# A change to a kernel

A Trainium2 kernel in raw Bass. Each change is traced through the code before it is run; then its result is given, and at the end why.

## The inputs

From the reference program:

~~~python
kernel_name = 'mk_perceiver_d1_seqx_r4_2d76fa'
~~~

The reference program's inputs, by name, type and shape:

~~~text
x: float32 [64, 32, 256]
ctx_1024: float32 [64, 257, 256]
L0_xattn_w_q: float32 [256, 1024]
L0_xattn_w_k: float32 [256, 1024]
L0_xattn_w_v: float32 [256, 1024]
L0_xattn_w_o: float32 [1024, 256]
L0_attn_Wq: float32 [256, 256]
L0_attn_Wk: float32 [256, 256]
L0_attn_Wv: float32 [256, 256]
L0_attn_Wo: float32 [256, 256]
L0_attn_bo: float32 [256]
L0_ffn_w_gate: float32 [704, 256]
L0_ffn_w_up: float32 [704, 256]
L0_ffn_w_down: float32 [256, 704]
~~~

## The kernel

This version passes the check below. Parts that the changes do not touch are left out, as marked.

~~~python
from contextlib import ExitStack
import concourse.bass as bass
from concourse import mybir
P = 128
ALU = mybir.AluOpType
ACT = mybir.ActivationFunctionType
F32 = mybir.dt.float32
U32 = mybir.dt.uint32
AX_X = mybir.AxisListType.X
LN_EPS = 1e-5
MASK_ADD = -10000.0
NEG_HUGE = -3.0e38
# ... lines 13 to 16 left out
QBLK = 16
class Chain:
    def __init__(self, eng, sem, per_tile):
        self.eng, self.sem, self.per_tile = eng, sem, per_tile
    def begin(self, tile):
        self.base, self.n = tile * self.per_tile, 0
    def __call__(self, ins):
        self.n += 1
        assert self.n <= self.per_tile
        ins.then_inc(self.sem, 1)
        self.eng.wait_ge(self.sem, self.base + self.n)
    def end(self):
        assert self.n == self.per_tile, (self.n, self.per_tile)
def perceiver_layer(nc, x, ctx_1024, xw_q, xw_k, xw_v, xw_o, sw_q, sw_k, sw_v, sw_o, sb_o,
                    w_gate, w_up, w_down, out):
    B, SQ, D = x.shape
    SK = ctx_1024.shape[1]
    XI = xw_q.shape[1]
    F = w_gate.shape[0]
    H = 16
    XD, SD = XI // H, D // H
    N = B * SQ
    T = N // P
    BT = P // SQ
    KD = D // P
    XP = XI // P
    FC = -(-F // P)
    FR = F - (FC - 1) * P
    NB, FB = D // QBLK, F // QBLK
# ... lines 46 to 49 left out
    with ExitStack() as ctx:
        def sb(name, shape, dt=F32):
            return ctx.enter_context(nc.sbuf_tensor(name, shape, dt))
        def sem(name):
            return ctx.enter_context(nc.semaphore(name))
        bank = [ctx.enter_context(nc.psum_tensor(f"bank{i}", [P, 512], F32)) for i in range(4)]
        bank45 = ctx.enter_context(nc.psum_tensor("bank45", [P, 2, 512], F32))
# ... lines 57 to 60 left out
        ident = sb("ident", [P, P])
# ... lines 62 to 67 left out
        wgT = sb("wgT", [P, KD, F])
        wuT = sb("wuT", [P, KD, F])
        wdT = sb("wdT", [P, FC, D])
        neg_half = sb("neg_half", [P, T])
# ... lines 72 to 74 left out
        xall = sb("xall", [P, T, D])
        NBLK = 2 * FC * NB + KD * FB
        WB = -(-NBLK // T)
        WS = WB * QBLK
        w_raw = sb("w_raw", [P, T * WS])
        needs_all_keys = sb("needs_all_keys", [P, 1], mybir.dt.int32)
        w_gate_at, w_up_at, w_down_at = 0, FC * D, 2 * FC * D
        SLAB = BT * SK * D // P
        with ExitStack() as st1:
            def psb(name, shape, dt=F32):
                return st1.enter_context(nc.sbuf_tensor("x_" + name, shape, dt))
            crows = psb("first_keys", [P, T, D])
            stats, mv = psb("ln_stats", [P, T, 6]), psb("ln_mv", [P, T, 2])
            ve, rstd = psb("ln_ve", [P, T]), psb("ln_rstd", [P, T])
# ... lines 89 to 136 left out
            with nc.Block() as block:
                @block.sync
                def _(sp):
# ... lines 140 to 144 left out
                    def load_weight(dst, w, done):
                        sp.dma_start(dst[:], w.rearrange("(c p) n -> p c n", p=P)).then_inc(done, 16)
# ... lines 147 to 153 left out
                    for at, w in ((w_gate_at, w_gate), (w_up_at, w_up)):
                        dst = w_raw[:, at:at + FC * D].rearrange("p (c d) -> p c d", c=FC)
                        sp.dma_start(dst[:, 0:FC - 1, :],
                                     w[0:(FC - 1) * P, :].rearrange("(c p) d -> p c d", p=P)).then_inc(s_w, 16)
                        sp.dma_start(dst[0:FR, FC - 1, :], w[(FC - 1) * P:F, :]).then_inc(s_w, 16)
                    sp.dma_start(w_raw[:, w_down_at:w_down_at + KD * F].rearrange("p (c f) -> p c f", c=KD),
                                 w_down.rearrange("(c p) f -> p c f", p=P)).then_inc(s_w, 16)
                    for dst, w in ((swq, sw_q), (swk, sw_k), (swv, sw_v), (swo, sw_o)):
                        sp.dma_start(dst[:], w.rearrange("(c p) n -> p c n", p=P)).then_inc(s_load, 16)
# ... lines 163 to 169 left out
                def _(pool):
                    def masks():
# ... lines 172 to 174 left out
                        for g in range(HG):
                            rows = slice(g * SQ, (g + 1) * SQ)
# ... lines 177 to 181 left out
                        pool.sem_inc(s_const_ready, 1)
                    def blanks():
# ... lines 184 to 186 left out
                        nc.gpsimd.memset(w_raw[:], 0.0).then_inc(s_zeroed, 1)
# ... lines 188 to 190 left out
                        for g in range(HG):
                            rows = slice(g * SQ, (g + 1) * SQ)
# ... lines 193 to 205 left out
                    for part, (t0, t1) in enumerate(((0, T0), (T0, T))):
                        pool.wait_ge(s_ve, part + 1)
                        nc.gpsimd.tensor_tensor(rstd[:, t0:t1], ve[:, t0:t1], neg_half[:, t0:t1],
                                                ALU.pow).then_inc(s_rstd, 1)
# ... lines 210 to 215 left out
                    pool.sem_inc(s_topsall, 1)
                @block.tensor
                def _(pe):
# ... lines 219 to 251 left out
                    def project_v(t):
                        for half in range(2):
                            for k in range(KD):
                                last = nc.tensor.matmul(bank45[:, half, :], xcT[:, KD + k, :],
                                                        xwv[:, k, half * 512:(half + 1) * 512],
                                                        start=(k == 0), stop=(k == KD - 1))
                        last.then_inc(s_v, 1)
# ... lines 259 to 308 left out
                def _(act):
                    def turned(src):
                        return src.rearrange("p (k n) -> p k n", n=P)
                    def copy_xc(t):
                        act.wait_ge(s_t, t + 1)
                        nc.scalar.copy(xcT[:], turned(bank[1][:])).then_inc(s_tc, 1)
                    def copy_q(t):
                        act.wait_ge(s_q, t + 1)
                        nc.scalar.copy(qT[:].rearrange("p (a j) n -> p a (j n)", a=2), bank67[:]).then_inc(s_qc, 1)
# ... lines 318 to 320 left out
                    def copy_v(t):
                        act.wait_ge(s_v, t + 1)
                        nc.scalar.copy(v[:].rearrange("p (a n) -> p a n", a=2), bank45[:]).then_inc(s_vc, 1)
                    def copy_o(t):
                        act.wait_ge(s_o, t + 1)
                        nc.scalar.copy(oT[:].rearrange("p (a j) n -> p a (j n)", a=2), bank45[:]).then_inc(s_oc, 1)
# ... lines 327 to 339 left out
                def _(dve):
                    def tile_of(buf, t):
                        return buf[:, bass.ds(t, 1), :].rearrange("p o d -> p (o d)")
                    def normalise(t):
                        nc.vector.tensor_scalar(xn[:], tile_of(xall, t), mv[:, bass.ds(t, 1), 0:1].rearrange(
                            "p o e -> p (o e)"), rstd[:, bass.ds(t, 1)], ALU.subtract, ALU.mult)
                        nc.vector.tensor_copy(c_now[:], tile_of(crows, t)).then_inc(s_xn, 1)
                    def spread_k(t):
                        dve.wait_ge(s_k, t + 1)
                        for a in range(2):
                            for i in range(2):
                                rows = slice(i * XD, (i + 1) * XD)
                                last = nc.vector.tensor_copy(
                                    kb[rows, 4 * a:4 * a + 4, :, i, :].rearrange("p j b k -> p (j b) k"),
                                    bank[2 + a][rows, :].rearrange("p (n k) -> p n k", k=SQ))
                        last.then_inc(s_kc, 1)
                    def softmax_shift(t):
# ... lines 357 to 362 left out
                        nc.vector.tensor_tensor(pr[:], pr[:], pm[:].unsqueeze(2).to_broadcast([P, H, SQ]),
                                                ALU.subtract).then_inc(s_sh, 1)
# ... lines 365 to 372 left out
                    def softmax_divide(t):
# ... lines 374 to 378 left out
                        for b in range(BT):
                            rows = slice(b * SQ, (b + 1) * SQ)
                            step(nc.vector.transpose(pT[rows, :, rows], pr[rows, :, :]))
                        dve.sem_inc(s_p, 1)
# ... lines 383 to 390 left out
                    def add_residual(t):
                        dve.wait_ge(s_y, t + 1)
                        nc.vector.tensor_tensor(tile_of(xall, t), bank[1][:, 0:D], tile_of(xall, t),
                                                ALU.add).then_inc(s_x1, 1)
                    dve.sem_inc(s_x1, 1)
                    dve.sem_inc(s_slu, 1)
# ... lines 397 to 399 left out
                    for part, (t0, t1) in enumerate(((0, T0), (T0, T))):
# ... lines 401 to 408 left out
                        dve.sem_inc(s_ve, 1)
# ... lines 410 to 452 left out
                    dve.sem_inc(s_reach, 1)
# ... lines 454 to 456 left out
                    dve.sem_inc(s_tops, 1)
                    dve.wait_ge(s_topsall, 1)
                    fin(nc.vector.tensor_scalar(twice[:], tops_all[:, 0:1], tops_all[:, 1:2], 2.0 * XD ** -0.5,
                                                 ALU.mult, ALU.mult))
# ... lines 461 to 496 stand in the diff
            xnT = psb("xnT_all", [P, KD, N])
            stats = psb("ln_stats", [P, T, 6])
            mv = psb("ln_mv", [P, T, 2])
            ve = psb("ln_ve", [P, T])
# ... lines 501 to 550 left out
            with nc.Block() as block:
                @block.sync
                def _(sp):
                    with failed(sp):
                        sp.dma_start(xall[:], x_dram).then_inc(s_xl, 16)
                        sp.sem_inc(s_yd, 16)
                        with sp.Fori(0, B) as b:
# ... lines 558 to 565 left out
                            sp.dma_start(y_scratch[bass.ds(b * SQ, SQ), :], y[:]).then_inc(s_yd, 16)
# ... lines 567 to 570 left out
                def _(pool):
                    with failed(pool):
                        pool.wait_ge(s_ve, 1)
                        nc.gpsimd.tensor_tensor(rstd[:], ve[:], neg_half[:], ALU.pow).then_inc(s_rstd, 1)
                @block.tensor
                def _(pe):
                    with failed(pe):
# ... lines 578 to 586 left out
                        pe.sem_inc(s_ct, 1)
# ... lines 588 to 656 left out
                def _(act):
                    with failed(act):
# ... lines 659 to 663 left out
                        act.sem_inc(s_kvc, 1)
                        act.sem_inc(s_yc, 1)
                        with act.Fori(0, B) as b:
                            act.wait_ge(s_ct, b + 2)
                            nc.scalar.copy(ctxT[:], keys[:, :, 0:SK]).then_inc(s_cc, 1)
                            for n in range(NKV):
                                act.wait_ge(s_kv, b * NKV + n + 1)
                                if n < XP:
                                    nc.scalar.copy(kT[:, n, :], bank45[:, n % 2, 0:SK]).then_inc(s_kvc, 1)
# ... lines 673 to 692 left out
                            nc.scalar.copy(y[:], bank67[0:SQ, 1, 0:D]).then_inc(s_yc, 1)
                @block.vector
                def _(dve):
                    with failed(dve):
# ... lines 697 to 705 left out
                        nc.vector.tensor_scalar(ve[:], mv[:, :, 1], LN_EPS, None, ALU.add).then_inc(s_ve, 1)
                        dve.wait_ge(s_rstd, 1)
                        for t in range(T):
                            if t >= 2:
                                dve.wait_ge(s_xt, t - 1)
                            nc.vector.tensor_scalar(xn[:, t % 2, :], xall[:, t, :], mv[:, t, 0:1], rstd[:, t:t + 1],
                                                    ALU.subtract, ALU.mult).then_inc(s_xn, 1)
# ... lines 713 to 716 left out
                        with dve.Fori(0, B) as b:
                            step.begin(b)
                            dve.wait_ge(s_q, b + 1)
                            for half in range(2):
                                rows = slice(half * XD, (half + 1) * XD)
                                nc.vector.tensor_copy(
                                    qz[rows, :, :].rearrange("p (j o) q -> p o j q", o=2)[:, half],
                                    bank[0][rows, 0:XP * SQ].rearrange("p (j q) -> p j q", j=XP)).then_inc(s_qc, 1)
                            for g in range(G):
# ... lines 726 to 735 left out
                                dve.sem_inc(s_p, 1)
                            step.end()
                        dve.wait_ge(s_yl, 16)
                        nc.vector.tensor_tensor(xall[:].rearrange("p t d -> p (t d)"),
                                                xall[:].rearrange("p t d -> p (t d)"),
                                                xnT[:].rearrange("p k n -> p (k n)"), ALU.add).then_inc(s_x1, 1)
                        dve.wait_ge(s_x1, 1)
# ... lines 743 to 750 stand in the diff
            a_kb = psb("a_kblocks", [P, KD, BT, HT, SQ])
            a_v = psb("a_v", [P, D])
            a_s = psb("a_s", [P, H, SQ])
            a_sT = psb("a_sT", [P, H, SQ])
            a_m = psb("a_m", [P, H])
            a_sum = psb("a_sum", [P, H])
            a_inv = psb("a_inv", [P, H])
            a_pT = psb("a_pT", [P, H, P])
# ... lines 759 to 761 left out
            f_stats, f_mv, f_ve, f_rstd = psb("f_stats", [P, 6]), psb("f_mv", [P, 4]), psb("f_ve", [P, 1]), \
                psb("f_rstd", [P, 1])
            f_xn = psb("f_xn", [P, D])
            f_pow = psb("f_pow", [P, F])
            f_amax, f_scale, f_inv = psb("f_amax", [P, FB]), psb("f_scale", [P, FB]), psb("f_inv", [P, FB])
            f_xq = psb("f_xq", [P, D])
            f_xqT = psb("f_xqT", [P, KD, P])
            f_th = psb("f_tanh", [P, F])
            f_h = psb("f_h", [P, F])
            f_hn = psb("f_hn", [P, F])
            f_hq = psb("f_hq", [P, F])
# ... lines 773 to 779 stand in the diff
            s_a_qk, s_a_qc, s_a_kb1 = sem("a_q_k1_projected"), sem("a_qT_ready"), sem("a_kblocks1_ready")
            s_a_v, s_a_vc = sem("a_v_projected"), sem("a_v_ready")
            s_a_s, s_a_sh, s_a_e = sem("a_scores"), sem("a_shifted"), sem("a_exp_ready")
            s_a_st, s_a_pd, s_a_pa = sem("a_exp_turned"), sem("a_probsT_dve_ready"), sem("a_probsT_act_ready")
            s_a_o, s_a_oc = sem("a_out"), sem("a_out_ready")
            s_a_ot, s_a_otc = sem("a_out_turned"), sem("a_outT_ready")
            s_a_y, s_a_res, s_x2 = sem("a_y_projected"), sem("a_residual_ready"), sem("x2_ready")
            s_f_ve, s_f_rstd = sem("f_var_ready"), sem("f_rstd_ready")
            s_f_xq, s_f_xt, s_f_xc = sem("f_xq_ready"), sem("f_xq_turned"), sem("f_xqT_ready")
# ... lines 789 to 804 stand in the diff
                    sp.sem_inc(s_stored, 16)
                    with sp.Fori(0, T) as t:
                        sp.wait_ge(s_f_out, t + 1)
                        sp.dma_start(out_dram[:, bass.ds(t, 1), :].rearrange("p o d -> p (o d)"),
                                     f_out[:]).then_inc(s_stored, 16)
                    sp.wait_ge(s_stored, 16 * T + 16)
                @block.gpsimd
                def _(pool):
                    def root(ve, rstd, ready, done, t):
                        pool.wait_ge(ready, t + 1)
                        nc.gpsimd.tensor_tensor(rstd[:], ve[:], neg_half[:, 0:1], ALU.pow).then_inc(done, 1)
                    def residual(t):
# ... lines 817 to 827 stand in the diff
                    steps(pool, step)
                @block.tensor
                def _(pe):
                    pe.wait_ge(s_clear, 2)
# ... lines 832 to 842 left out
                    def turn_h(t):
                        pe.wait_ge(s_f_hq, t + 1)
                        for c in range(FC):
                            m = P if c < FC - 1 else FR
                            last = nc.tensor.transpose(bank45[0:m, c // 4, (c % 4) * P:(c % 4 + 1) * P],
                                                       f_hq[:, c * P:c * P + m], ident[:])
                        last.then_inc(s_f_ht, 1)
                    def turn_xn(t):
                        pe.wait_ge(s_n_xn, t + 1)
                        for k in range(KD):
                            last = nc.tensor.transpose(bank[0][:, k * P:(k + 1) * P], n_xn[:, k * P:(k + 1) * P],
                                                       ident[:])
                        last.then_inc(s_n_xt, 1)
                    def down_product(t, shifted):
# ... lines 857 to 875 stand in the diff
                                    last = nc.tensor.matmul(dst[:, c0 // 512, 0:c1 - c0], f_xqT[:, k, :],
                                                            w[:, k, c0:c1], start=(k == 0), stop=(k == KD - 1))
                            last.then_inc(done, 1)
                    def values(t):
                        pe.wait_ge(s_a_vc, t + 1)
                        pe.wait_ge(s_a_pd, t + 1)
                        pe.wait_ge(s_a_pa, t + 1)
                        for h in range(H):
# ... lines 884 to 893 stand in the diff
                                last = nc.tensor.matmul(dst, w[:, k, j * P:(j + 1) * P], n_xnT[:, k, :],
                                                        start=(k == 0), stop=(k == KD - 1))
                            if w is swk:
                                last.then_inc(s_a_qk if j else s_a_k0, 1)
                    def project_v(t, hidden):
                        if hidden is not None:
                            pe.wait_ge(s_f_h, hidden)
                        for k in range(KD):
                            last = nc.tensor.matmul(bank67[:, 1, D:2 * D], n_xnT[:, k, :], swv[:, k, :],
                                                    start=(k == 0), stop=(k == KD - 1))
                        last.then_inc(s_a_v, 1)
                    def turn_o(t):
                        pe.wait_ge(s_a_oc, t + 1)
                        for k in range(KD):
                            last = nc.tensor.transpose(bank[0][:, k * P:(k + 1) * P], a_o[:, k * P:(k + 1) * P],
                                                       ident[:])
                        last.then_inc(s_a_ot, 1)
                    def output(t):
                        pe.wait_ge(s_a_otc, t + 1)
                        for k in range(KD):
# ... lines 914 to 940 stand in the diff
                @block.scalar
                def _(act):
                    act.wait_ge(s_clear, 2)
                    def turned(src, n):
                        return src.rearrange("p (k n) -> p k n", n=P)[:, 0:n, :]
                    def copy_h(t):
                        act.wait_ge(s_f_ht, t + 1)
                        src = bank45[:].rearrange("p a (c n) -> p (a c) n", n=P)
                        nc.scalar.copy(f_hqT[0:FR, FC - 1, :], src[0:FR, FC - 1, :])
                        nc.scalar.copy(f_hqT[:, 0:FC - 1, :], src[:, 0:FC - 1, :]).then_inc(s_f_hc, 1)
                    def copy_xn(t):
                        act.wait_ge(s_n_xt, t + 1)
                        nc.scalar.copy(n_xnT[:], turned(bank[0][:, :], KD)).then_inc(s_n_xc, 1)
                    def exp(t):
                        act.wait_ge(s_a_sh, t + 1)
                        nc.scalar.activation(a_s[:], a_s[:], ACT.Exp).then_inc(s_a_e, 1)
                    def copy_xq(t):
                        act.wait_ge(s_f_xt, t + 1)
                        nc.scalar.copy(f_xqT[:], turned(bank67[:, 1, :], KD)).then_inc(s_f_xc, 1)
                    def scatter(t):
                        act.wait_ge(s_a_st, t + 1)
                        for b in (2, 3):
                            rows = slice(b * SQ, (b + 1) * SQ)
                            last = nc.scalar.copy(a_pT[rows, :, rows], a_sT[rows, :, :])
                        last.then_inc(s_a_pa, 1)
                    def tanh(t):
                        act.wait_ge(s_f_g, t + 1)
                        nc.scalar.activation(f_th[:], bank45[:].rearrange("p a n -> p (a n)")[:, 0:F], ACT.Tanh,
                                             scale=0.5).then_inc(s_f_th, 1)
                    def copy_qk(t):
                        act.wait_ge(s_a_qk, t + 1)
                        nc.scalar.copy(a_qT[:], turned(bank[3][:, :], KD)).then_inc(s_a_qc, 1)
# ... lines 973 to 976 left out
                        last.then_inc(s_a_kb1, 1)
                    def copy_v(t):
                        act.wait_ge(s_a_v, t + 1)
                        nc.scalar.copy(a_v[:], bank67[:, 1, D:2 * D]).then_inc(s_a_vc, 1)
# ... lines 981 to 999 stand in the diff
                            copy_oT(t)
                        if project:
                            copy_v(t + 1)
# ... lines 1003 to 1024 stand in the diff
                        a_step(nc.vector.scalar_tensor_tensor(
                            out=a_s[:], in0=bank[2][:].rearrange("p (h k) -> p h k", h=H), scalar=D ** -0.5,
                            in1=causal[:].unsqueeze(1).to_broadcast([P, H, SQ]), op0=ALU.mult, op1=ALU.add))
# ... lines 1028 to 1044 stand in the diff
                        a_step(nc.vector.tensor_reduce(a_sum[:], a_s[:], AX_X, ALU.add))
                        dve.wait_ge(s_a_st, t + 1)
                        for b in (0, 1):
                            rows = slice(b * SQ, (b + 1) * SQ)
                            last = nc.vector.tensor_copy(a_pT[rows, :, rows], a_sT[rows, :, :])
                        last.then_inc(s_a_pd, 1)
                        a_step(nc.vector.reciprocal(a_inv[:], a_sum[:]))
                    def add_out(t):
                        dve.wait_ge(s_f_d, t + 1)
# ... lines 1054 to 1059 stand in the diff
                            in1=bank45[:].rearrange("p a n -> p (a n)")[:, 0:F], op0=ALU.add, op1=ALU.mult))
                        dve.wait_ge(s_f_u, t + 1)
                        nc.vector.scalar_tensor_tensor(
                            out=f_h[:], in0=f_h[:], scalar=0.5,
                            in1=bank67[:].rearrange("p a n -> p (a n)")[:, 0:F], op0=ALU.mult,
                            op1=ALU.mult).then_inc(s_f_h, 1)
                    def divide(t):
                        dve.wait_ge(s_a_o, t + 1)
                        nc.vector.tensor_tensor(a_o[:].rearrange("p (h d) -> p h d", h=H),
                                                bank[1][:, 0:D].rearrange("p (h d) -> p h d", h=H),
                                                a_inv[:].unsqueeze(2).to_broadcast([P, H, SD]),
                                                ALU.mult).then_inc(s_a_oc, 1)
                    def scale_h(t):
                        dve.wait_ge(s_f_h, t + 1)
                        scale_blocks(nc, f_step, blocks(f_h[:]), blocks(f_hn[:]), f_amax[:], f_scale[:], f_inv[:], FB)
                    def spread_k(t):
                        dve.wait_ge(s_a_k0, t + 1)
                        nc.vector.tensor_tensor(
                            a_kb[:, 0],
                            bank[2][:, 0:P].rearrange("p (b k) -> p b k", b=BT).unsqueeze(2)
                            .to_broadcast([P, BT, HT, SQ]),
                            head_rows[:].unsqueeze(1).unsqueeze(3).to_broadcast([P, BT, HT, SQ]),
                            ALU.mult).then_inc(s_a_kb0, 1)
                    def add_y(t):
                        dve.wait_ge(s_a_y, t + 1)
                        dve.wait_ge(s_a_res, t + 1)
                        a_step(nc.vector.tensor_tensor(tile_of(t), bank[1][:, 0:D], a_res[:], ALU.add))
                        dve.sem_inc(s_x2, 1)
                        a_step.end()
# ... lines 1089 to 1122 stand in the diff
    nc.vector.tensor_scalar(mv[:, 0:1], stats[:, 1:2], stats[:, 4:5], 0.5, ALU.add, ALU.mult)
    nc.vector.tensor_scalar(mv[:, 1:2], stats[:, 1:2], stats[:, 4:5], 0.5, ALU.subtract, ALU.mult)
    step(nc.vector.tensor_scalar(mv[:, 2:3], stats[:, 2:3], stats[:, 5:6], 1.0 / n, ALU.add, ALU.mult))
    step(nc.vector.scalar_tensor_tensor(out=mv[:, 3:4], in0=mv[:, 1:2], scalar=mv[:, 1:2], in1=mv[:, 2:3],
                                        op0=ALU.mult, op1=ALU.add))
def scale_blocks(nc, step, w, xn, amax, scale, inv, nb):
    step(nc.vector.tensor_reduce(amax, w, AX_X, ALU.max, apply_absolute_value=True))
    step(nc.vector.tensor_scalar(scale, amax, 1.0 / 6.0, 1e-12, ALU.mult, ALU.max))
    step(nc.vector.reciprocal(inv, scale))
    step(nc.vector.tensor_tensor(xn, w, inv.unsqueeze(2).to_broadcast([P, nb, QBLK]), ALU.mult))
def round_blocks(nc, step, xn, p2, scale, nb, out, done):
    flat = xn.rearrange("p n e -> p (n e)")
    step(nc.vector.tensor_scalar(p2.bitcast(U32), flat.bitcast(U32), EXPONENT_BITS, None, ALU.bitwise_and))
    step(nc.vector.tensor_scalar(p2, p2, 1.0, ROUND_MAGIC, ALU.max, ALU.mult))
    step(nc.vector.scalar_tensor_tensor(out=flat, in0=flat, scalar=BELOW_ONE, in1=p2, op0=ALU.mult, op1=ALU.add))
    step(nc.vector.tensor_tensor(flat, flat, p2, ALU.subtract))
    nc.vector.tensor_tensor(out, xn, scale.unsqueeze(2).to_broadcast([P, nb, QBLK]), ALU.mult).then_inc(done, 1)
# ... lines 1140 to 1142 left out
def kernel(**inputs):
# ... lines 1144 to 1149 left out
    for name in _INS:
        a = _np.ascontiguousarray(inputs[name])
        arrays[f"in_{name}_dram"] = a
        args.append(nc.dram_tensor(f"in_{name}_dram", a.shape, _mybir.dt.from_np(a.dtype), kind="ExternalInput").ap())
    for i, (shape, dtype) in enumerate(_OUTS):
        dt = _mybir.dt.from_np(_np.dtype(dtype))
        args.append(nc.dram_tensor(f"out_{i}_dram", shape, dt, kind="ExternalOutput").ap())
# ... lines 1157 to 1160 left out
~~~

## The check

Each version is built for the chip and then run in the instruction-level simulator with its race detector on. The run must end, and the outputs must be finite and agree with the reference within bounds. A version can fail by a data race, a semaphore race, a deadlock, NaN or inf, wrong values, a read of memory that it has not written, or a refusal by the build. The simulator fills memory that was never written with NaN and refuses most reads of bytes that still belong to an earlier tile. The race detector takes semaphore waits and drains, with what follows from them, as order. Queue order serves between TensorE's matmuls and transposes, except in the row-tile case below; on another engine it does not order a compute instruction's write after an earlier compute instruction's read, whatever the distance. It also counts as data races, when nothing orders them, two engines on one PSUM bank and 32-partition quadrant, reads included; two matmuls from different row tiles of one tiling mode into one bank and quadrant; and two Pool instructions in which different Q7 cores both read or both write the same 16 partitions, the cores being counted from each operand's start partition. A wait on an engine's compute instruction covers its earlier compute instructions. Most reads of SBUF or PSUM bytes last written under another tensor's name are refused, padding included.

## Change 1, to the kernel above

~~~diff
--- before.py
+++ after.py
@@ -461,36 +461,6 @@
                     fin(nc.vector.tensor_scalar(needs_all_keys[:], twice[:], SCORE_ROOM, 0.0, ALU.is_le,
                                                  ALU.is_equal))
                     fin.end()
-            s_wt, s_wtc = sem("weights_turned"), sem("weights_copied")
-            groups = []
-            for at, dst in ((w_gate_at, wgT), (w_up_at, wuT)):
-                for k in range(KD):
-                    for c0, c1 in ((0, 4), (4, FC)):
-                        n = min(c1 * P, F) - c0 * P
-                        groups.append(([(at + c * D + k * P, P, min(P, F - c * P), (c - c0) * P)
-                                        for c in range(c0, c1)], P, n, dst[:, k, c0 * P:c0 * P + n]))
-            for c0 in range(0, FC, 2):
-                for rows, cs in ((P, [c for c in (c0, c0 + 1) if F - c * P >= P]),
-                                 (FR, [c for c in (c0, c0 + 1) if F - c * P < P])):
-                    if cs:
-                        groups.append(([(w_down_at + k * F + c * P, rows, P, (i * KD + k) * P)
-                                        for i, c in enumerate(cs) for k in range(KD)], rows, len(cs) * D,
-                                       wdT[0:rows, cs[0]:cs[-1] + 1, :].rearrange("p c d -> p (c d)")))
-            with nc.Block() as block:
-                @block.tensor
-                def _(pe):
-                    for n, (parts, rows, width, dst) in enumerate(groups):
-                        if n >= 4:
-                            pe.wait_ge(s_wtc, n - 3)
-                        for src, m, r, col in parts:
-                            last = nc.tensor.transpose(bank[n % 4][0:m, col:col + r], w_raw[0:r, src:src + m],
-                                                       ident[0:r, 0:r])
-                        last.then_inc(s_wt, 1)
-                @block.scalar
-                def _(act):
-                    for n, (parts, rows, width, dst) in enumerate(groups):
-                        act.wait_ge(s_wt, n + 1)
-                        nc.scalar.copy(dst, bank[n % 4][0:rows, 0:width]).then_inc(s_wtc, 1)
         with ExitStack() as st1:
             def psb(name, shape, dt=F32):
                 return st1.enter_context(nc.sbuf_tensor("g_" + name, shape, dt))
@@ -743,8 +713,8 @@
         with ExitStack() as st2:
             def psb(name, shape, dt=F32):
                 return st2.enter_context(nc.sbuf_tensor(name, shape, dt))
-            n_stats, n_mv, n_ve, n_rstd = psb("n_stats", [P, 6]), psb("n_mv", [P, 4]), psb("n_ve", [P, 1]), \
-                psb("n_rstd", [P, 1])
+            n_stats, n_mv, n_ve, n_rstd = psb("n_stats", [P, T, 6]), psb("n_mv", [P, T, 2]), psb("n_ve", [P, T]), \
+                psb("n_rstd", [P, T])
             n_xn = psb("n_xn", [P, D])
             n_xnT = psb("n_xnT", [P, KD, P])
             a_qT = psb("a_qT", [P, KD, P])
@@ -773,7 +743,8 @@
             f_hqT = psb("f_hqT", [P, FC, P])
             f_out = psb("f_out", [P, D])
             s_clear = sem("pads_cleared")
-            s_n, s_a, s_f = sem("n_dve_steps"), sem("a_dve_steps"), sem("f_dve_steps")
+            s_n, s_a = sem("n_dve_steps"), sem("a_dve_steps")
+            s_fx, s_f = sem("x_dve_steps"), sem("f_dve_steps")
             s_n_ve, s_n_rstd, s_n_xn = sem("n_var_ready"), sem("n_rstd_ready"), sem("n_xn_ready")
             s_n_xt, s_n_xc = sem("n_xn_turned"), sem("n_xnT_ready")
             s_a_k0, s_a_kb0 = sem("a_k0_projected"), sem("a_kblocks0_ready")
@@ -789,16 +760,65 @@
             s_f_g, s_f_u, s_f_th, s_f_h = sem("f_gate"), sem("f_up"), sem("f_tanh_ready"), sem("f_hidden_ready")
             s_f_hq, s_f_ht, s_f_hc = sem("f_hq_ready"), sem("f_hq_turned"), sem("f_hqT_ready")
             s_f_d, s_f_out, s_stored = sem("f_down"), sem("f_out_ready"), sem("out_stored")
-            N_STEPS, A_STEPS, F_STEPS = 3, 5, 3 + 1 + 8 + 1 + 8
+            A_STEPS, X_STEPS, F_STEPS = 5, 3 + 1 + 8, 1 + 8
             def steps(eng, step):
-                step(-1, False, True, False, False)
-                step(0, True, True, False, False)
-                step(1, True, True, True, False)
-                with eng.Fori(2, T - 1) as t:
-                    step(t, True, True, True, True)
-                step(T - 1, True, False, True, True)
-                step(T, False, False, True, True)
-                step(T + 1, False, False, False, True)
+                for t in range(-1, 3):
+                    step(t, True, t >= 0, t >= 1, t >= 2, False)
+                with eng.Fori(3, T - 1) as t:
+                    step(t, True, True, True, True, True)
+                for t in range(T - 1, T + 3):
+                    step(t, False, t < T, t <= T, t <= T + 1, True)
+            s_wt, s_wtc = sem("weights_turned"), sem("weights_copied")
+            groups = []
+            for at, dst in ((w_gate_at, wgT), (w_up_at, wuT)):
+                for k in range(KD):
+                    for c0, c1 in ((0, 4), (4, FC)):
+                        n = min(c1 * P, F) - c0 * P
+                        groups.append(([(at + c * D + k * P, P, min(P, F - c * P), (c - c0) * P)
+                                        for c in range(c0, c1)], P, n, dst[:, k, c0 * P:c0 * P + n]))
+            for c0 in range(0, FC, 2):
+                for rows, cs in ((P, [c for c in (c0, c0 + 1) if F - c * P >= P]),
+                                 (FR, [c for c in (c0, c0 + 1) if F - c * P < P])):
+                    if cs:
+                        groups.append(([(w_down_at + k * F + c * P, rows, P, (i * KD + k) * P)
+                                        for i, c in enumerate(cs) for k in range(KD)], rows, len(cs) * D,
+                                       wdT[0:rows, cs[0]:cs[-1] + 1, :].rearrange("p c d -> p (c d)")))
+            with nc.Block() as block:
+                @block.tensor
+                def _(pe):
+                    for n, (parts, rows, width, dst) in enumerate(groups):
+                        if n >= 4:
+                            pe.wait_ge(s_wtc, n - 3)
+                        for src, m, r, col in parts:
+                            last = nc.tensor.transpose(bank[n % 4][0:m, col:col + r], w_raw[0:r, src:src + m],
+                                                       ident[0:r, 0:r])
+                        last.then_inc(s_wt, 1)
+                @block.scalar
+                def _(act):
+                    for n, (parts, rows, width, dst) in enumerate(groups):
+                        act.wait_ge(s_wt, n + 1)
+                        nc.scalar.copy(dst, bank[n % 4][0:rows, 0:width]).then_inc(s_wtc, 1)
+                @block.vector
+                def _(dve):
+                    step = Chain(dve, s_n, 3)
+                    step.begin(0)
+                    for t in range(T):
+                        last = nc.vector.bn_stats(n_stats[:, t, :], xall[:, t, :])
+                    step(last)
+                    for t in range(T):
+                        last = nc.vector.bn_aggr(n_mv[:, t, :], n_stats[:, t, :])
+                    step(last)
+                    step(nc.vector.tensor_scalar(n_ve[:], n_mv[:, :, 1], LN_EPS, None, ALU.add))
+                    dve.sem_inc(s_n_ve, 1)
+                    dve.wait_ge(s_n_rstd, 1)
+                    nc.vector.tensor_scalar(n_xn[:], xall[:, 0, :], n_mv[:, 0, 0:1], n_rstd[:, 0:1], ALU.subtract,
+                                            ALU.mult).then_inc(s_n_xn, 1)
+                @block.gpsimd
+                def _(pool):
+                    nc.gpsimd.memset(a_pT[:], 0.0).then_inc(s_clear, 1)
+                    nc.gpsimd.memset(f_hqT[:], 0.0).then_inc(s_clear, 1)
+                    pool.wait_ge(s_n_ve, 1)
+                    nc.gpsimd.tensor_tensor(n_rstd[:], n_ve[:], neg_half[:], ALU.pow).then_inc(s_n_rstd, 1)
             with nc.Block() as block:
                 @block.sync
                 def _(sp):
@@ -817,11 +837,9 @@
                         pool.wait_ge(s_a_sh, t + 1)
                         nc.gpsimd.tensor_tensor(a_res[:], xall[:, bass.ds(t, 1), :].rearrange("p o d -> p (o d)"),
                                                 bo_rows[:], ALU.add).then_inc(s_a_res, 1)
-                    def step(t, attend, project, gate, down):
-                        if gate:
+                    def step(t, project, attend, norm, gate, down):
+                        if norm:
                             root(f_ve, f_rstd, s_f_ve, s_f_rstd, t - 1)
-                        if project:
-                            root(n_ve, n_rstd, s_n_ve, s_n_rstd, t + 1)
                         if attend:
                             pool.wait_ge(s_clear, 2)
                             residual(t)
@@ -857,19 +875,26 @@
                         pe.wait_ge(s_f_hc, t + 1)
                         if shifted is not None:
                             pe.wait_ge(s_a_sh, shifted)
+                        else:
+                            pe.wait_ge(s_f_out, t)
                         for c in range(FC):
                             last = nc.tensor.matmul(bank[2][:, 0:D], f_hqT[:, c, :], wdT[:, c, :],
                                                     start=(c == 0), stop=(c == FC - 1))
                         last.then_inc(s_f_d, 1)
-                    def turn_xq(t, copied):
-                        pe.wait_ge(s_a_vc, copied)
+                    def turn_xq(t, projected):
+                        if projected:
+                            pe.wait_ge(s_a_vc, t + 3)
+                        else:
+                            pe.wait_ge(s_f_h, t)
                         pe.wait_ge(s_f_xq, t + 1)
                         for k in range(KD):
                             last = nc.tensor.transpose(bank67[:, 1, k * P:(k + 1) * P], f_xq[:, k * P:(k + 1) * P],
                                                        ident[:])
                         last.then_inc(s_f_xt, 1)
-                    def gate_up(t):
+                    def gate_up(t, copied):
                         pe.wait_ge(s_f_xc, t + 1)
+                        if copied is not None:
+                            pe.wait_ge(s_f_hc, copied)
                         for w, dst, done in ((wgT, bank45, s_f_g), (wuT, bank67, s_f_u)):
                             for k in range(KD):
                                 for c0, c1 in ((0, 512), (512, F)):
@@ -884,10 +909,12 @@
                             last = nc.tensor.matmul(bank[1][:, h * SD:(h + 1) * SD], a_pT[:, h, :],
                                                     a_v[:, h * SD:(h + 1) * SD], start=True, stop=True)
                         last.then_inc(s_a_o, 1)
-                    def project_qk(t, added):
+                    def project_qk(t, added, shifted):
                         pe.wait_ge(s_n_xc, t + 1)
                         if added is not None:
                             pe.wait_ge(s_f_out, added)
+                        elif shifted is not None:
+                            pe.wait_ge(s_a_sh, shifted)
                         for w, j, dst in ((swk, 0, bank[2][:, 0:P]), (swq, 0, bank[3][:, 0:P]),
                                           (swq, 1, bank[3][:, P:2 * P]), (swk, 1, bank[3][:, 2 * P:3 * P])):
                             for k in range(KD):
@@ -914,27 +941,27 @@
                             last = nc.tensor.matmul(bank[1][:, 0:D], a_oT[:, k, :], swo[:, k, :],
                                                     start=(k == 0), stop=(k == KD - 1))
                         last.then_inc(s_a_y, 1)
-                    def step(t, attend, project, gate, down):
+                    def step(t, project, attend, norm, gate, down):
+                        if gate:
+                            turn_xq(t - 2, attend)
                         if attend:
                             scores(t)
                         if down:
-                            turn_h(t - 2)
+                            turn_h(t - 3)
                         if project:
                             turn_xn(t + 1)
+                        if gate:
+                            gate_up(t - 2, t - 2 if down else None)
                         if down:
-                            down_product(t - 2, t + 1 if attend else None)
-                        if gate:
-                            turn_xq(t - 1, t + 1 if attend else T)
-                            gate_up(t - 1)
+                            down_product(t - 3, t + 1 if attend else None)
+                        if project:
+                            project_qk(t + 1, t - 2 if down else None, t + 1 if attend else None)
                         if attend:
                             pe.wait_ge(s_x2, t + 1)
                             values(t)
-                        if project:
-                            project_qk(t + 1, t - 1 if down else None)
-                        if attend:
                             turn_o(t)
                         if project:
-                            project_v(t + 1, t if gate else None)
+                            project_v(t + 1, t - 1 if gate else None)
                         if attend:
                             output(t)
                     steps(pe, step)
@@ -981,19 +1008,19 @@
                     def copy_oT(t):
                         act.wait_ge(s_a_ot, t + 1)
                         nc.scalar.copy(a_oT[:], turned(bank[0][:, :], KD)).then_inc(s_a_otc, 1)
-                    def step(t, attend, project, gate, down):
+                    def step(t, project, attend, norm, gate, down):
+                        if gate:
+                            copy_xq(t - 2)
                         if down:
-                            copy_h(t - 2)
+                            copy_h(t - 3)
                         if project:
                             copy_xn(t + 1)
                         if attend:
                             exp(t)
                         if gate:
-                            copy_xq(t - 1)
+                            tanh(t - 2)
                         if attend:
                             scatter(t)
-                        if gate:
-                            tanh(t - 1)
                         if project:
                             copy_qk(t + 1)
                         if attend:
@@ -1003,22 +1030,19 @@
                     steps(act, step)
                 @block.vector
                 def _(dve):
-                    nc.vector.memset(a_pT[:], 0.0).then_inc(s_clear, 1)
-                    nc.vector.memset(f_hqT[:], 0.0).then_inc(s_clear, 1)
                     dve.sem_inc(s_x2, 1)
-                    dve.wait_ge(s_clear, 2)
-                    n_step = Chain(dve, s_n, N_STEPS)
                     a_step = Chain(dve, s_a, A_STEPS)
+                    x_step = Chain(dve, s_fx, X_STEPS)
                     f_step = Chain(dve, s_f, F_STEPS)
                     def tile_of(t):
                         return xall[:, bass.ds(t, 1), :].rearrange("p o d -> p (o d)")
                     def blocks(a):
                         return a.rearrange("p (n e) -> p n e", e=QBLK)
-                    def statistics(t, chain, stats, mv, ve, done):
-                        chain.begin(t)
-                        chain(nc.vector.bn_stats(stats[:], tile_of(t)))
-                        variance(nc, chain, stats, mv)
-                        nc.vector.tensor_scalar(ve[:], mv[:, 3:4], LN_EPS, None, ALU.add).then_inc(done, 1)
+                    def statistics(t):
+                        x_step.begin(t)
+                        x_step(nc.vector.bn_stats(f_stats[:], tile_of(t)))
+                        variance(nc, x_step, f_stats, f_mv)
+                        nc.vector.tensor_scalar(f_ve[:], f_mv[:, 3:4], LN_EPS, None, ALU.add).then_inc(s_f_ve, 1)
                     def shift(t):
                         a_step.begin(t)
                         dve.wait_ge(s_a_s, t + 1)
@@ -1028,17 +1052,20 @@
                         a_step(nc.vector.tensor_reduce(a_m[:], a_s[:], AX_X, ALU.max))
                         nc.vector.tensor_tensor(a_s[:], a_s[:], a_m[:].unsqueeze(2).to_broadcast([P, H, SQ]),
                                                 ALU.subtract).then_inc(s_a_sh, 1)
-                    def normalise_f(t):
+                    def normalise_f(t, turned):
                         dve.wait_ge(s_f_rstd, t + 1)
-                        f_step(nc.vector.tensor_scalar(f_xn[:], tile_of(t), f_mv[:, 0:1], f_rstd[:], ALU.subtract,
+                        x_step(nc.vector.tensor_scalar(f_xn[:], tile_of(t), f_mv[:, 0:1], f_rstd[:], ALU.subtract,
                                                        ALU.mult))
                         xv = blocks(f_xn[:])
-                        scale_blocks(nc, f_step, xv, xv, f_amax[:, 0:NB], f_scale[:, 0:NB], f_inv[:, 0:NB], NB)
-                        round_blocks(nc, f_step, xv, f_pow[:, 0:D], f_scale[:, 0:NB], NB, blocks(f_xq[:]), s_f_xq)
+                        scale_blocks(nc, x_step, xv, xv, f_amax[:, 0:NB], f_scale[:, 0:NB], f_inv[:, 0:NB], NB)
+                        if turned is not None:
+                            dve.wait_ge(s_f_xt, turned)
+                        round_blocks(nc, x_step, xv, f_pow[:, 0:D], f_scale[:, 0:NB], NB, blocks(f_xq[:]), s_f_xq)
+                        x_step.end()
                     def normalise_n(t):
-                        dve.wait_ge(s_n_rstd, t + 1)
-                        nc.vector.tensor_scalar(n_xn[:], tile_of(t), n_mv[:, 0:1], n_rstd[:], ALU.subtract,
-                                                ALU.mult).then_inc(s_n_xn, 1)
+                        nc.vector.tensor_scalar(n_xn[:], tile_of(t),
+                                                n_mv[:, bass.ds(t, 1), 0:1].rearrange("p o e -> p (o e)"),
+                                                n_rstd[:, bass.ds(t, 1)], ALU.subtract, ALU.mult).then_inc(s_n_xn, 1)
                     def sums(t):
                         dve.wait_ge(s_a_e, t + 1)
                         nc.vector.transpose(a_sT[:], a_s[:]).then_inc(s_a_st, 1)
@@ -1054,6 +1081,7 @@
                         dve.wait_ge(s_stored, 16 * t + 16)
                         nc.vector.tensor_tensor(f_out[:], bank[2][:, 0:D], tile_of(t), ALU.add).then_inc(s_f_out, 1)
                     def hidden(t):
+                        f_step.begin(t)
                         dve.wait_ge(s_f_th, t + 1)
                         f_step(nc.vector.scalar_tensor_tensor(
                             out=f_h[:], in0=f_th[:], scalar=1.0,
@@ -1089,34 +1117,30 @@
                     def round_h(t):
                         round_blocks(nc, f_step, blocks(f_hn[:]), f_pow[:], f_scale[:], FB, blocks(f_hq[:]), s_f_hq)
                         f_step.end()
-                    def step(t, attend, project, gate, down):
+                    def step(t, project, attend, norm, gate, down):
+                        if project and attend:
+                            normalise_n(t + 1)
+                        if norm:
+                            statistics(t - 1)
                         if attend:
                             shift(t)
-                        if gate:
-                            statistics(t - 1, f_step, f_stats, f_mv, f_ve, s_f_ve)
-                        if project:
-                            statistics(t + 1, n_step, n_stats, n_mv, n_ve, s_n_ve)
-                            n_step.end()
-                        if gate:
-                            normalise_f(t - 1)
-                        if project:
-                            normalise_n(t + 1)
+                        if norm:
+                            normalise_f(t - 1, t - 1 if gate else None)
                         if attend:
                             sums(t)
                         if down:
-                            add_out(t - 2)
+                            add_out(t - 3)
                         if gate:
-                            hidden(t - 1)
+                            hidden(t - 2)
+                            scale_h(t - 2)
+                        if project:
+                            spread_k(t + 1)
                         if attend:
                             divide(t)
                         if gate:
-                            scale_h(t - 1)
-                        if project:
-                            spread_k(t + 1)
+                            round_h(t - 2)
                         if attend:
                             add_y(t)
-                        if gate:
-                            round_h(t - 1)
                     steps(dve, step)
 def variance(nc, step, stats, mv):
     n = 256
~~~

### Trace

1. Hunks in order.
 - Hunk 1 removes the weight-turning block (groups, s_wt, s_wtc, bank[0..3], w_raw to wgT/wuT/wdT) from before the `g_` section.
 - Hunk 2 widens n_stats, n_mv, n_ve and n_rstd to T tiles.
 - Hunk 3 adds s_fx.
 - Hunk 4 sets A_STEPS=5, X_STEPS=12, F_STEPS=9, rewrites `steps` over t=-1..T+2, and re-adds the weight block with DVE statistics and Pool memsets/pow.
 - Hunk 5 drops the n root on Pool.
 - Hunks 6 to 8 change PE waits and order.
 - Hunk 9 changes ACT order.
 - Hunks 10 to 14 change DVE: the memsets and their wait go, x_step is split from f_step, normalise_f gains a `turned` wait, and the order changes.

2. Moved weight block. w_raw, ident, wgT, wuT and wdT come from `sb`, so they live in the outer stack and outlast the `g_` pool. The readers of wgT and wdT are gate_up and down_product, in the following Block. Whether the unseen lines 501 to 550 use w_raw as scratch cannot be seen; they are unchanged and nothing printed does so. The added DVE and Pool parts touch no PSUM, so bank[n%4] stays PE/ACT with the same waits.

3. New statistics. DVE: T bn_stats, `step(last)` waits s_n 1, T bn_aggr, wait 2, tensor_scalar, wait 3, then `dve.sem_inc(s_n_ve, 1)`. A wait on the last covers the earlier ones. Pool's pow takes three SBUF operands [P,T]. DVE waits `s_n_rstd` 1 and writes n_xn. The chain holds three calls against a limit of 3. Growth is about 40T bytes less 48, so a space sum is not needed.

4. Were the memsets' waits lost? DVE no longer waits s_clear, yet sums writes a_pT. Both memsets precede Pool's pow, and DVE waits s_n_rstd, which covers them. ACT and PE still open with `wait_ge(s_clear, 2)`. The f_hqT pad rows below FR keep their zeros.

5. Schedule. The first trips are -1,0,1,2; the Fori runs 3..T-2; then T-1..T+2. Norm handles t-1: first 0 at t=1, last T-1 at t=T. Gate handles t-2: 0 at t=2, T-1 at T+1. Down handles t-3: 0 at t=3, T-1 at T+2. Each tile is covered once for T at least 5; here T = 64 * 32 / 128 = 16.

6. Chain counts. x: bn_stats 1, variance 2, normalise 1, scale_blocks 4, round_blocks 4 gives 12. f: hidden 1, 4, 4 gives 9. a: stt, max, sum, reciprocal, add_y gives 5. The asserts hold, and each begin gets the tile number its own stage uses.

7. n_xn: s_n_xn is 1 before the pipeline; at t=0 normalise_n(1) makes it 2, and turn_xn(1) waits 2. Could DVE overwrite n_xn while turn_xn(t) reads? DVE passed spread_k(t) in step t-1, on s_a_k0 from project_qk(t), which follows turn_xn(t) on PE. For t=0 that is spread_k(0) in step -1. Tile t+1 of xall is still untouched by add_y, so the stored statistics match it.

8. bank67[:,1]. turn_xq(t-2) waits s_a_vc at t+1, that is copy_v(t) of step t-1. Its other old reader is hidden(t-3); project_v(t) had waited `s_f_h` at t-2, exactly that. At t=2: s_a_vc 3 is copy_v(2), from step 1. At t=T: the else branch waits s_f_h at T-2, hidden(T-3); at T+1, T-1, hidden(T-2). project_v(t+1) waits s_f_h at t-1, hidden(t-2), before starting in that bank. gate_up waits s_f_xc, so copy_xq has left it.

9. bank45. turn_h(t-3) waits s_f_hq t-2, after hidden(t-3) and its tanh. gate_up(t-2) waits s_f_hc t-2, copy_h(t-3). At t=2 there is no down and nothing to wait for. At T+1: s_f_hc T-1 is copy_h(T-2), issued on ACT that same step before tanh.

10. bank[2]. scores(t) is followed by down_product(t-3), waiting s_a_sh t+1 (shift(t) read). project_qk(t+1) waits s_f_out t-2, add_out(t-3). For t=0..2 the elif waits s_a_sh t+1. For t=T: down_product(T-3) waits s_f_out T-3, add_out(T-4), while shift(T-1) was awaited in step T-1. At T+2: s_f_out T-1, add_out(T-2). The unseen scores must read the a_kb and a_qT waits, whose producers keep their counts.

11. bank[0] and bank[1]. turn_xn(t+1) follows output(t-1), which waited copy_oT(t-1). turn_o(t) follows project_qk's s_n_xc wait. values(t) waits s_x2 t+1, meaning add_y(t-1); output follows the s_a_oc wait in turn_o.

12. Shared f_amax, f_scale, f_inv, f_pow. normalise_f(t-1) and scale_h/round_h(t-2) both use them. Does a normalise_f fall between scale_h and round_h? No: only spread_k and divide do. round_h's last read of f_scale and f_hn has no Chain wait, but add_y's a_step wait is on a later DVE instruction and covers it before the next normalise_f. At t=T normalise_f's last f_scale read is covered by hidden's first f_step wait before scale_h; at T+1 that same wait covers round_h(T-2).

13. f_xq: normalise_f(t-1) waits s_f_xt t-1, turn_xq(t-2), before round_blocks writes it. At t=1 the None case has no reader. f_hq: round_h(t-2) comes after add_out(t-3), whose s_f_d wait follows turn_h(t-3). f_th: tanh waits s_f_g, and that gate_up follows turn_h(t-3). f_xqT, f_hqT and n_xnT: the PE signal ACT awaits comes after the old reads. f_ve and f_rstd are fenced by s_f_ve and s_f_rstd.

14. a_pT and a_sT: DVE's divide(t-1) wait on s_a_o includes s_a_pd and s_a_pa, so sums(t) may overwrite. a_res: residual(t) waits shift(t), issued after the add_y(t-1) wait.

15. Deadlock, middle trip t=5. PE turn_xq(3) needs copy_v(5) from step 4 and f_xq(3) from step 4. DVE's shift(5) needs scores(5); normalise_f(4) needs turn_xq(3), already first on PE, and Pool root(4). ACT exp(5) then tanh(3), which needs gate_up(3), needing copy_xq(3) and copy_h(2), earlier on ACT. DVE sums(5) needs exp(5). add_out(2) needs down_product(2), which needs shift(5). hidden(3) needs tanh(3). spread_k(6) needs project_qk(6), which needs add_out(2), earlier. divide(5) needs scatter(5), after tanh(3). project_v(6) needs hidden(3). No cycle. In T..T+2 the chain shrinks with no new wait on a later item.

16. Weighing. Nothing printed fails. The riskiest new access is turn_xq's write into bank67[:,1] over hidden's and copy_v's reads, closed by `pe.wait_ge(s_a_vc, t + 3)` together with project_v's s_f_h wait. The residual risk is in unseen lines (w_raw use). The forecast is that the version passes.

Verdict before the run: it passes the check (chance of passing: 88 in 100).

### Result

The version passed the check.

## Why change 1 passed

A near version failed with a data race:

~~~text
PsumBankConflict: PSUM bank conflict (core 0): PE WRITE(bank2) and the earlier DVE READ(bank2) both use PSUM bank 2, partitions 0-31, and nothing orders them: the earlier instruction is DVE instruction #574 and engine PE is only synchronized with DVE instructions through #573.
[cut]
~~~

From that version to this one (the hunks that bear on the fault; 3 others are left out):

~~~diff
--- before.py
+++ after.py
@@ -903,8 +910,10 @@
                                                     a_v[:, h * SD:(h + 1) * SD], start=True, stop=True)
                         last.then_inc(s_a_o, 1)
-                    def project_qk(t, added):
+                    def project_qk(t, added, shifted):
                         pe.wait_ge(s_n_xc, t + 1)
                         if added is not None:
                             pe.wait_ge(s_f_out, added)
+                        elif shifted is not None:
+                            pe.wait_ge(s_a_sh, shifted)
                         for w, j, dst in ((swk, 0, bank[2][:, 0:P]), (swq, 0, bank[3][:, 0:P]),
                                           (swq, 1, bank[3][:, P:2 * P]), (swk, 1, bank[3][:, 2 * P:3 * P])):
@@ -935,17 +944,17 @@
                     def step(t, project, attend, norm, gate, down):
                         if gate:
-                            turn_xq(t - 2, t + 1 if attend else T)
+                            turn_xq(t - 2, attend)
                         if attend:
                             scores(t)
+                        if down:
+                            turn_h(t - 3)
                         if project:
                             turn_xn(t + 1)
-                        if down:
-                            turn_h(t - 3)
                         if gate:
-                            gate_up(t - 2)
+                            gate_up(t - 2, t - 2 if down else None)
                         if down:
                             down_product(t - 3, t + 1 if attend else None)
                         if project:
-                            project_qk(t + 1, t - 2 if down else None)
+                            project_qk(t + 1, t - 2 if down else None, t + 1 if attend else None)
                         if attend:
                             pe.wait_ge(s_x2, t + 1)
~~~

The weakest place is bank 2 in the first trips. There `scores(t)` writes it, the shift's `in0=bank[2][:]` reads it on the Vector engine, and `project_qk(t + 1)` writes it again. While `down` is false (t = 0, 1, 2) no `down_product` stands between them to wait on `s_a_sh`. The passing version orders the pair with `elif shifted is not None: pe.wait_ge(s_a_sh, shifted)`.

The near version lacks that line. At t = 0 its `project_qk(1)` waits only on `s_n_xc`, which follows `normalise_n(1)`, issued just before `shift(0)`. This matches the message: PE is synchronized "through #573", and the next instruction, #574, reads bank 2. The pair is likely `normalise_n(1)` and the scaling read in `shift(0)`; the message gives numbers, not names.

Before the whole change, `project_qk` stood after `values(t)`, whose wait on `s_a_pd` came later than the shift. Moving it earlier removed that cover.

The new `pe.wait_ge(s_f_out, t)` looks redundant: from T on, earlier PE waits such as that of `turn_h` on `s_f_hq` already follow the previous `add_out` (not run).

The deciding rule is the PSUM collision rule, given by the message and the Trainium skill's PSUM page: a TensorE write and a VectorE read of one bank and quadrant need a semaphore. The page states it as a hardware error.

The trace in hindsight. The forecast was right. Step 10 decided it: "For t=0..2 the elif waits s_a_sh t+1" is the wait whose absence fits the near version's message. Step 16 ranked `turn_xq` on bank 67 as the riskiest access, while the recorded failure was on bank 2.

One slip, in step 1: "Hunks 10 to 14"; the diff has 13 hunks. The chain counts 12, 9 and 5, the growth of 40T less 48 bytes, and the semaphore values in steps 7 to 10 and 15 recount correctly.

Steps 2 and 10 leaned on left-out lines: scratch use of `w_raw` and the body of `scores`. The pass settles those doubts only for the paths that the simulator executed.

To carry over. When a product into a shared PSUM bank is moved ahead of work whose waits used to cover it, check the pipeline's first trips, where optional stages and their waits are absent, for a wait on the bank's last reader.
